# A change to a kernel

A Trainium2 kernel in Tile for eight cores. Each change is traced through the code before it is run; then its result is given, and at the end why.

## The inputs

From the reference program:

~~~python
kernel_name = 'mk_conv_preact_d1_conv_nchw512_2eafdf'
def setup_float32(seed: int = 0):
    np.random.seed(seed)
    _w = jnp.asarray
    def _rec_inputs():
        import jax
        import jax.numpy as jnp
        _gk = jax.random.key(0)
        x = -0.0002928 + 1 * jax.random.normal(jax.random.fold_in(_gk, 1), (8, 512, 32, 32), jnp.float32)
        return x
    x = _rec_inputs()
    def _L0_conv_setup():
        import jax, jax.numpy as jnp
        import numpy as np
        B, C1, C2, N, F, HEADS, E = (8, 512, 512, 2, 32, 4, 0.5)
        C = int(C2 * E)
        HD = C // HEADS
        BN_EPS = 0.001
        def conv2d(x, w, pad):
            return jax.lax.conv_general_dilated(x, w, (1, 1), [(pad, pad), (pad, pad)], dimension_numbers=('NCHW', 'OIHW', 'NCHW'))
        def bn_eval(x, p):
            g, b, m, v = p
            s = (g / jnp.sqrt(v + BN_EPS))[:, None, None]
            return (x - m[:, None, None]) * s + b[:, None, None]
        def cbs(x, w, p, pad):
            return jax.nn.silu(bn_eval(conv2d(x, w, pad), p))
        def bot_attention(x, qkv_w, rw, rh):
            b, c, h, w = x.shape
            hw = h * w
            qkv = conv2d(x, qkv_w, 0).reshape(b, 3, HEADS, HD, hw)
            q, k, v = (qkv[:, 0], qkv[:, 1], qkv[:, 2])
            r = (rw + rh).reshape(1, HEADS, HD, hw)
            logits = jnp.einsum('bhdi,bhdj->bhij', q, k + r) * HD ** (-0.5)
            a = jax.nn.softmax(logits, axis=-1)
            out = jnp.einsum('bhij,bhdj->bhdi', a, v)
            return out.reshape(b, c, h, w)
        key = jax.random.key(0)
        ks = iter(jax.random.split(key, 32))
        def nrm(shape, s=0.05):
            return jax.random.normal(next(ks), shape, jnp.float32) * s
        def bnp(cc):
            return jnp.stack([1.0 + 0.1 * jax.random.normal(next(ks), (cc,), jnp.float32), 0.1 * jax.random.normal(next(ks), (cc,), jnp.float32), 0.1 * jax.random.normal(next(ks), (cc,), jnp.float32), 0.5 + jax.random.uniform(next(ks), (cc,), jnp.float32)])
        return {'x': jax.random.normal(next(ks), (B, C1, F, F), jnp.float32), 'cv1_w': nrm((2 * C, C1, 1, 1)), 'cv1_bn': bnp(2 * C), 'cv2_w': nrm((C2, (2 + N) * C, 1, 1)), 'cv2_bn': bnp(C2), 'm_cv1_w': nrm((N, C, C, 3, 3)), 'm_cv1_bn': jnp.stack([bnp(C) for _ in range(N)]), 'm_qkv_w': nrm((N, 3 * C, C, 1, 1)), 'm_rw': jax.random.normal(next(ks), (N, 1, HEADS, HD, 1, F), jnp.float32), 'm_rh': jax.random.normal(next(ks), (N, 1, HEADS, HD, F, 1), jnp.float32), 'm_cv2_w': nrm((N, C, C, 1, 1)), 'm_cv2_bn': jnp.stack([bnp(C) for _ in range(N)])}
    _L0_conv_all = _L0_conv_setup()
    _L0_conv_in = {k: v for k, v in _L0_conv_all.items() if k in ('cv1_w', 'cv1_bn', 'cv2_w', 'cv2_bn', 'm_cv1_w', 'm_cv1_bn', 'm_qkv_w', 'm_rw', 'm_rh', 'm_cv2_w', 'm_cv2_bn', )}
    del _L0_conv_all
    return {
        "x": x,
        "L0_conv_cv1_w": _L0_conv_in["cv1_w"],
        "L0_conv_cv1_bn": _L0_conv_in["cv1_bn"],
        "L0_conv_cv2_w": _L0_conv_in["cv2_w"],
        "L0_conv_cv2_bn": _L0_conv_in["cv2_bn"],
        "L0_conv_m_cv1_w": _L0_conv_in["m_cv1_w"],
        "L0_conv_m_cv1_bn": _L0_conv_in["m_cv1_bn"],
        "L0_conv_m_qkv_w": _L0_conv_in["m_qkv_w"],
        "L0_conv_m_rw": _L0_conv_in["m_rw"],
        "L0_conv_m_rh": _L0_conv_in["m_rh"],
        "L0_conv_m_cv2_w": _L0_conv_in["m_cv2_w"],
        "L0_conv_m_cv2_bn": _L0_conv_in["m_cv2_bn"],
    }
def setup_inputs():
    return {k: jnp.asarray(v).astype(jnp.bfloat16) for k, v in setup_float32(0).items()}
~~~

## The kernel

This version passes the check below.

~~~python
from contextlib import ExitStack
import concourse.bass as bass
from concourse import mybir
from concourse.libnrt import PhysicalAddress
from concourse.masks import make_identity
from concourse.replica_groups import get_dma_mask_from_physical, logical_to_physical_core_id
BF = mybir.dt.bfloat16
F32 = mybir.dt.float32
ACT = mybir.ActivationFunctionType
ALU = mybir.AluOpType
ENG = mybir.EngineType
GROUPS = [list(range(8))]
def input_shard_spec():
    mesh = ("core_a", "core_b", "hbm")
    return {
        "x": (mesh, None, None, None),
        "L0_conv_m_cv1_w": ("core_a", "core_b", "hbm", None, None),
        "L0_conv_m_qkv_w": ("core_a", "core_b", "hbm", None, None),
        "L0_conv_m_cv2_w": ("core_a", "core_b", "hbm", None, None),
        "L0_conv_cv2_w": (("core_a", "core_b"), "hbm", None, None),
    }
def kernel(tc, ins, outs):
    with ExitStack() as es:
        K(tc, ins, outs[0], es).run()
class K:
    def __init__(self, tc, ins, out, es):
        self.tc, self.nc, self.ins, self.out, self.es = tc, tc.nc, ins, out, es
        pool = lambda name, bufs, **k: es.enter_context(tc.tile_pool(name=name, bufs=bufs, **k))
        self.cp = pool("cp", 1)
        self.pp = pool("pp", 2)
        PS = bass.MemoryType.PSUM
        self.psS = pool("psS", 2, space=PS)
        self.psA = pool("psA", 1, space=PS)
        self.psM = pool("psM", 3, space=PS)
        self.dr = pool("dr", 1, space=bass.MemoryType.DRAM)
    def pS(self, dt=F32, shape=(128, 2, 512)):
        return self.psS.tile(list(shape), dt, name="pS", tag="pS")
    def pA(self):
        return self.psA.tile([128, 4, 65], F32, name="pA", tag="pA")
    def pA_warm(self):
        return self.psA.tile([128, 512], F32, name="pA", tag="pA")
    def pM(self, dt=F32, shape=(128, 512)):
        return self.psM.tile(list(shape), dt, name="pM", tag="pM")
    def load(self):
        nc, cp, ins = self.nc, self.cp, self.ins
        self.x_sb = cp.tile([128, 4, 1024], BF, name="x_sb")
        xv = ins["x"][0].rearrange("(t p) h w -> p t (h w)", p=128)
        self.m1n = m1n = cp.tile([128, 1152], BF, name="m1n", tag="v", bufs=2)
        self.w1n = w1n = cp.tile([128, 4, 512], BF, name="w1n", tag="q", bufs=2)
        self.qkn = qkn = cp.tile([128, 3, 128], BF, name="qkn")
        self.m2n = m2n = cp.tile([128, 128], BF, name="m2n")
        self.c2n = c2n = cp.tile([128, 512], BF, name="c2n", tag="ship", bufs=2)
        self.bnn = bnn = cp.tile([64, 128], BF, name="bnn")
        self.rw = cp.tile([128, 2, 2, 32], BF, name="rw")
        self.rh = cp.tile([128, 2, 2, 32], BF, name="rh")
        nc.sync.dma_start(m1n[:], ins["L0_conv_m_cv1_w"][0].rearrange("o i a b -> o (i a b)"))
        for t in range(4):
            (nc.sync if t % 2 else nc.scalar).dma_start(self.x_sb[:, t], xv[:, t])
        nc.scalar.dma_start(w1n[:], ins["L0_conv_cv1_w"].rearrange("(t p) i a b -> p t (i a b)", p=128))
        nc.sync.dma_start(bnn[0:16], ins["L0_conv_cv1_bn"].rearrange("k (t p) -> (k t) p", p=128))
        nc.sync.dma_start(bnn[16:32], ins["L0_conv_cv2_bn"].rearrange("k (t p) -> (k t) p", p=128))
        nc.sync.dma_start(bnn[32:48], ins["L0_conv_m_cv1_bn"].rearrange("n k (t p) -> (n k t) p", p=128))
        nc.sync.dma_start(bnn[48:64], ins["L0_conv_m_cv2_bn"].rearrange("n k (t p) -> (n k t) p", p=128))
        nc.sync.dma_start(qkn[:], ins["L0_conv_m_qkv_w"][0].rearrange("(j o) i a b -> o j (i a b)", j=3))
        nc.sync.dma_start(m2n[:], ins["L0_conv_m_cv2_w"][0].rearrange("o i a b -> o (i a b)"))
        nc.sync.dma_start(c2n[:], ins["L0_conv_cv2_w"].rearrange("o i a b -> o (i a b)"))
        for n in range(2):
            nc.sync.dma_start(self.rw[:, n], ins["L0_conv_m_rw"][n].rearrange("z (t e) d a b -> (z e d) t (a b)", e=2))
            nc.sync.dma_start(self.rh[:, n], ins["L0_conv_m_rh"][n].rearrange("z (t e) d a b -> (z e d) t (a b)", e=2))
    def warm(self, n):
        for _ in range(n):
            self.nc.tensor.matmul(self.wps[:], self.wz[:, 0:128], self.wz[:], start=True, stop=True)
    def constants(self):
        nc, cp = self.nc, self.cp
        self.RC = cp.tile([128, 64], F32, name="RC")
        self.nrc = 0
        self.late = []
        self.step = 0
        self.ones = cp.tile([128, 16], BF, name="ones")
        nc.vector.memset(self.ones[:], 1.0)
        self.wz = cp.tile([128, 512], BF, name="wz", tag="z")
        nc.vector.memset(self.wz[:], 0.0)
        self.wps = self.pA_warm()
        self.ident = ident = cp.tile([128, 128], BF, name="ident")
        make_identity(nc, ident[:])
        self.gm = gm = cp.tile([128, 128], F32, name="gm", tag="ship", bufs=2)
        nc.gpsimd.memset(gm[:], 1.0 / 16.0)
        gm3 = gm[:].rearrange("p (a b) -> p a b", b=16)
        nc.gpsimd.affine_select(out=gm3, in_=gm3, compare_op=ALU.is_ge, fill=0.0, base=0,
                                pattern=[[-16, 8], [0, 16]], channel_multiplier=1)
        nc.gpsimd.affine_select(out=gm3, in_=gm3, compare_op=ALU.is_ge, fill=0.0, base=15,
                                pattern=[[16, 8], [0, 16]], channel_multiplier=-1)
        self.eps = cp.tile([128, 2], F32, name="eps")
        nc.vector.memset(self.eps[:, 0:1], 1e-5)
        nc.vector.memset(self.eps[:, 1:2], 1e-3)
        self.tiny = cp.tile([128, 1], F32, name="tiny")
        nc.scalar.activation(self.tiny[:], self.eps[:, 0:1], ACT.Sqrt)
        for y in self.yp:
            for r in (0, 33):
                nc.gpsimd.memset(y[:, :, r, :], 0.0)
                nc.gpsimd.memset(y[:, :, 1:33, r], 0.0)
        self.y0 = cp.tile([128, 2, 1024], BF, name="y0")
    def bn_transpose(self):
        self.pbn = self.pS(BF, (128, 64))
        self.nc.tensor.transpose(self.pbn[:], self.bnn[:], self.ident[0:64, 0:64])
    def bn_gather(self):
        nc, cp, pbn = self.nc, self.cp, self.pbn
        self.prm = prm = cp.tile([128, 4, 16], F32, name="prm")
        nc.vector.tensor_copy(prm[:, :, 0:8].rearrange("p k (a t) -> p a k t", a=2),
                              pbn[:, 0:32].rearrange("p (a k t) -> p a k t", a=2, k=4))
        for i in range(2):
            nc.vector.tensor_copy(prm[:, :, 8 + 4 * i:12 + 4 * i].rearrange("p k (n t) -> p n k t", n=2),
                                  pbn[:, 32 + 16 * i:48 + 16 * i].rearrange("p (n k t) -> p n k t", n=2, k=4))
        self.bnt = cp.tile([128, 16], F32, name="bntmp")
        nc.scalar.activation(self.bnt[:], prm[:, 3], ACT.Sqrt, bias=self.eps[:, 1:2])
    def bn_params(self):
        nc, cp = self.nc, self.cp
        g, b, m, v = (self.prm[:, k] for k in range(4))
        self.hs = hs = cp.tile([128, 16], F32, name="hs")
        self.hb = hb = cp.tile([128, 16], F32, name="hb")
        self.fs = fs = cp.tile([128, 16], F32, name="fs")
        self.fb = fb = cp.tile([128, 16], F32, name="fb")
        tmp = self.bnt
        nc.vector.reciprocal(tmp[:], tmp[:])
        nc.vector.tensor_tensor(fs[:], tmp[:], g, op=ALU.mult)
        nc.vector.tensor_tensor(tmp[:], fs[:], m, op=ALU.mult)
        nc.vector.tensor_tensor(fb[:], b, tmp[:], op=ALU.subtract)
        self.ns = ns = cp.tile([128, 16], F32, name="ns")
        nc.gpsimd.tensor_scalar(hs[:], fs[:], 0.5, 0.0, op0=ALU.mult, op1=ALU.add)
        nc.gpsimd.tensor_scalar(ns[:], fs[:], -0.5, 0.0, op0=ALU.mult, op1=ALU.add)
        nc.gpsimd.tensor_scalar(hb[:], fb[:], 0.5, 0.0, op0=ALU.mult, op1=ALU.add)
    def wino_weights(self):
        nc, pp = self.nc, self.pp
        w = self.m1n[:].rearrange("o (i a b) -> o b a i", a=3, b=3)
        t = pp.tile([128, 3, 128], F32, name="P", tag="P", bufs=5)
        self.u12 = u = pp.tile([128, 2, 3, 128], BF, name="P", tag="P", bufs=5)
        nc.gpsimd.tensor_tensor(t[:], w[:, 0], w[:, 2], op=ALU.add)
        nc.gpsimd.tensor_tensor(u[:, 0], t[:], w[:, 1], op=ALU.add)
        nc.gpsimd.tensor_tensor(u[:, 1], t[:], w[:, 1], op=ALU.subtract)
    def prep_weights(self, i):
        nc = self.nc
        if i == 0:
            w = self.m1n[:].rearrange("o (i a b) -> o b a i", a=3, b=3)
            blocks = [w[:, b, a] for b in (0, 2) for a in range(3)]
        elif i == 1:
            blocks = [self.u12[:, b, a] for b in range(2) for a in range(3)]
        else:
            blocks = [self.qkn[:, j] for j in range(3)] + [self.m2n[:]] + [self.c2n[:, 128 * k:128 * k + 128] for k in range(4)]
        nb = len(blocks)
        pw = self.pS(BF, (128, 16, 128))
        for b in range(nb):
            nc.tensor.transpose(pw[:, b], blocks[b], self.ident[:])
        if i == 1:
            nc.scalar.mul(self.mine[i], pw[:, 0:nb], 0.5)
        else:
            nc.scalar.copy(self.mine[i], pw[:, 0:nb])
    def send_weights(self, i):
        cc, every = self.cc, self.every
        inc = cc.remote_dma_broadcast_einops(every[i][:], self.mine[i].rearrange("p a b -> p (a b)"),
                                             remote_sem=cc.sems[i], repeat="R p f -> S p R f")
        return inc
    def w_conv(self, n, kt, j, dy, m):
        i, half = (0, j // 3) if j in (0, 3) else (1, j - 1)
        c = 128 * (3 * half + dy)
        return self.every[i][:, 4 * n + 2 * m + kt, c:c + 128]
    def w_qk(self, n, kt, j, m):
        ot = 2 * j + m
        return self.every[2][:, 4 * n + 2 * (ot // 3) + kt, 128 * (ot % 3):128 * (ot % 3) + 128]
    def w_v(self, n, kt):
        return self.every[2][:, 4 * n + 2 + kt, 128:384]
    def w_m2(self, n, kt, m):
        return self.every[2][:, 4 * n + 2 * m + kt, 384:512]
    def w_c2(self, kt, m):
        c = 512 + 128 * (kt % 4)
        return self.every[2][:, 2 * m + kt // 4, c:c + 128]
    def cv1_weights(self, kt):
        nc = self.nc
        pw = self.pM(BF, (128, 512))
        for ot in range(4):
            nc.tensor.transpose(pw[:, 128 * ot:128 * ot + 128], self.w1n[:, ot, 128 * kt:128 * kt + 128], self.ident[:])
        nc.scalar.copy(self.w1T[:, kt], pw[:])
    def gn_stats(self):
        nc, cp, x_sb = self.nc, self.cp, self.x_sb
        st = cp.tile([128, 3, 2, 6], F32, name="st")
        self.mv = mv = cp.tile([128, 4, 2], F32, name="mv")
        junk = cp.tile([128, 1024], BF, name="junk", tag="rr")
        self.sq = sq = cp.tile([128, 4], F32, name="sq")
        for t in (0, 1, 2):
            for h in range(2):
                nc.vector.bn_stats(st[:, t, h], x_sb[:, t, 512 * h:512 * h + 512])
            nc.vector.bn_aggr(mv[:, t], st[:, t].rearrange("p a b -> p (a b)"))
        nc.scalar.activation(junk[:], x_sb[:, 3], ACT.Identity, scale=1.0 / 1024, accum_out=mv[:, 3, 0:1])
        nc.scalar.activation(junk[:], x_sb[:, 3], ACT.Square, scale=1.0 / 32, accum_out=mv[:, 3, 1:2])
        nc.vector.tensor_mul(sq[:, 0:3], mv[:, 0:3, 0], mv[:, 0:3, 0])
        nc.vector.tensor_add(mv[:, 0:3, 1], mv[:, 0:3, 1], sq[:, 0:3])
    def gn_groups_mm(self):
        mv = self.mv
        self.pg = pg = self.pS(F32, (128, 4, 2))
        self.nc.tensor.matmul(pg[:].rearrange("p a b -> p (a b)"), self.gm[:], mv[:].rearrange("p a b -> p (a b)"), start=True, stop=True)
    def gn_groups(self):
        nc, cp = self.nc, self.cp
        sq, pg = self.sq, self.pg
        gst = cp.tile([128, 4, 2], F32, name="gst")
        self.gsc = gsc = cp.tile([128, 4], F32, name="gsc")
        self.gbi = gbi = cp.tile([128, 4], F32, name="gbi")
        nc.vector.tensor_copy(gst[:], pg[:])
        nc.vector.tensor_mul(sq[:], gst[:, :, 0], gst[:, :, 0])
        nc.vector.tensor_sub(gsc[:], gst[:, :, 1], sq[:])
        nc.scalar.activation(gsc[:], gsc[:], ACT.Sqrt, bias=self.eps[:, 0:1])
        self.bn_gather()
        nc.vector.reciprocal(gsc[:], gsc[:])
        nc.vector.scalar_tensor_tensor(gbi[:], gst[:, :, 0], -1.0, gsc[:], op0=ALU.mult, op1=ALU.mult)
    def gn_apply(self):
        nc = self.nc
        gsc, gbi = self.gsc, self.gbi
        self.xn = self.cp.tile([128, 4, 1024], BF, name="xn", tag="xn")
        for t in range(4):
            nc.vector.tensor_scalar(self.xn[:, t], self.x_sb[:, t], gsc[:, t:t + 1], gbi[:, t:t + 1], op0=ALU.mult, op1=ALU.add)
    def silu_act(self, dst, p, slot, key=None, folded=False):
        sc, bi = (2.0, 0.0) if folded else (self.fs[:, slot:slot + 1], self.fb[:, slot:slot + 1])
        self.nc.scalar.activation(dst, p, ACT.Silu, bias=bi, scale=sc)
    def silu(self, dst, p, slot, key=None, folded=False, slow=False):
        nc = self.nc
        n = 1
        for s in p.shape[1:]:
            n *= s
        self.flush(3)
        T = self.pp.tile([128, 512], F32, name="T", tag="T", bufs=6)
        v = lambda t: t[:, 0:n] if len(dst.shape) == 2 else t[:, 0:n].rearrange("p (r w) -> p r w", w=32)
        h = p
        if not folded:
            H = self.pp.tile([128, 512], F32, name="H", tag="H", bufs=3)
            nc.vector.tensor_scalar(H[:, 0:n], p, self.hs[:, slot:slot + 1], self.hb[:, slot:slot + 1], op0=ALU.mult, op1=ALU.add)
            h = v(H)
        stages = [lambda: nc.scalar.activation(T[:, 0:n], p if folded else H[:, 0:n], ACT.Tanh),
                  lambda: nc.vector.scalar_tensor_tensor(dst, v(T), 1.0, h, op0=ALU.add, op1=ALU.mult)]
        self.push(key, stages, slow)
    def silu2(self, dst, p, slot, extra, key=None, act=False, pool=False, part=None, slow=False):
        nc = self.nc
        Z = self.pp.tile([128, 2, 256], BF, name="Z", tag="Z", bufs=2)
        z = Z[:] if len(dst.shape) == 3 else Z[:].rearrange("p k (r w) -> p k r w", w=32)
        if act:
            for m in range(2):
                nc.scalar.activation(Z[:, m], p[:, m], ACT.Silu, bias=self.fb[:, slot + m:slot + m + 1], scale=self.fs[:, slot + m:slot + m + 1])
            nc.vector.tensor_tensor(dst, extra, z, op=ALU.add)
            return
        self.flush(3)
        T = self.pp.tile([128, 512], F32, name="T", tag="T", bufs=6)
        H = self.pp.tile([128, 512], F32, name="H", tag="H", bufs=3)
        for m in range(2):
            sc, bi = self.hs[:, slot + m:slot + m + 1], self.hb[:, slot + m:slot + m + 1]
            if part is None:
                nc.vector.tensor_scalar(H[:, 256 * m:256 * m + 256], p[:, m], sc, bi, op0=ALU.mult, op1=ALU.add)
            else:
                nc.vector.scalar_tensor_tensor(H[:, 256 * m:256 * m + 256], p[:, m], sc, part[:, m], op0=ALU.mult, op1=ALU.add)
        def finish():
            nc.vector.scalar_tensor_tensor(Z[:].rearrange("p k f -> p (k f)"), T[:], 1.0, H[:], op0=ALU.add, op1=ALU.mult)
            (nc.gpsimd if pool else nc.vector).tensor_tensor(dst, extra, z, op=ALU.add)
        self.push(key, [lambda: nc.scalar.activation(T[:], H[:], ACT.Tanh), finish], slow)
    def push(self, key, stages, slow):
        if not slow:
            stages.pop(0)()
        self.late.append((key, self.step, stages))
    def flush(self, keep=0):
        while len(self.late) > keep:
            for f in self.late.pop(0)[2]:
                f()
    def need(self, *keys):
        for x in self.late:
            if x[0] in keys:
                for f in x[2]:
                    f()
        self.late = [x for x in self.late if x[0] not in keys]
    def age(self):
        for x in self.late:
            if x[1] < self.step:
                x[2].pop(0)()
        self.late = [x for x in self.late if x[2]]
    def inner(self, i, k, r0, nr):
        return self.yp[i][:, k, 1 + r0:1 + r0 + nr, 1:33]
    def cv1(self, m, h):
        nc = self.nc
        p = self.pM()[:] if m < 2 or h else self.pS()[:, 0]
        for kt in range(4):
            nc.tensor.matmul(p, self.w1T[:, kt, 128 * m:128 * m + 128], self.xn[:, kt, 512 * h:512 * h + 512],
                             start=kt == 0, stop=kt == 3)
        if m < 2:
            self.silu(self.y0[:, m, 512 * h:512 * h + 512], p, m, key=f"c{h}", slow=True)
        else:
            self.silu_act(self.inner(0, m - 2, 16 * h, 16), p.rearrange("p (r w) -> p r w", w=32), m)
    def vtrans(self, n, r0, nr, kt=slice(0, 2), eng=("v", "v", "g", "g")):
        self.need(*(f"y{b}" for b in range(max(r0 - 1, 0) // 8, (r0 + nr - 2) // 8 + 1)))
        e = {"v": self.nc.vector, "g": self.nc.gpsimd}
        y = self.yp[n]
        d = [y[:, kt, r0:r0 + nr, k:k + 31:2] for k in range(4)]
        for g, j, x0, x1, op in zip(eng, (1, 2, 0, 3), (1, 2, 0, 1), (2, 1, 2, 3), (ALU.add,) + (ALU.subtract,) * 3):
            e[g].tensor_tensor(self.V[:, kt, j, r0:r0 + nr], d[x0], d[x1], op=op)
    def conv_half(self, c, pair):
        nc, pp = self.nc, self.pp
        n, m, r0, nr, silu = c["arg"]
        k = 16 * nr
        slot = 8 + 2 * n + m
        sc, nsc, bi = (t[:, slot:slot + 1] for t in (self.hs, self.ns, self.hb))
        p = c[pair] = self.pM()[:]
        for half, j in enumerate(pair):
            i = 0
            for kt in range(2):
                for dy in range(3):
                    nc.tensor.matmul(p[:, half * k:half * k + k], self.w_conv(n, kt, j, dy, m), self.V[:, kt, j, dy + r0:dy + r0 + nr],
                                     start=i == 0, stop=i == 5)
                    i += 1
        if pair == (1, 2):
            C = pp.tile([128, 256], F32, name="C", tag="C")
            T = c["T"] = pp.tile([128, 512], F32, name="T", tag="T", bufs=6)
            ev, od = (T[:, 0:2 * k].rearrange("p (a b) -> p b a", b=2)[:, i] for i in range(2))
            nc.vector.tensor_scalar(C[:, 0:k], p[:, 0:k], sc, bi, op0=ALU.mult, op1=ALU.add)
            nc.vector.scalar_tensor_tensor(ev, p[:, k:2 * k], sc, C[:, 0:k], op0=ALU.mult, op1=ALU.add)
            nc.vector.scalar_tensor_tensor(od, p[:, k:2 * k], nsc, C[:, 0:k], op0=ALU.mult, op1=ALU.add)
        if len(c) == 4:
            T, p = c["T"], c[0, 3]
            ev, od = (T[:, 0:2 * k].rearrange("p (a b) -> p b a", b=2)[:, i] for i in range(2))
            nc.vector.scalar_tensor_tensor(ev, p[:, 0:k], sc, ev, op0=ALU.mult, op1=ALU.add)
            nc.vector.scalar_tensor_tensor(od, p[:, k:2 * k], nsc, od, op0=ALU.mult, op1=ALU.add)
            silu(self.z[:, m, 32 * r0:32 * (r0 + nr)], T[:, 0:2 * k], slot, key="z", folded=True)
    def conv(self, n, m, r0, nr, silu):
        c = {"arg": (n, m, r0, nr, silu)}
        self.conv_half(c, (1, 2))
        self.conv_half(c, (0, 3))
    def new_z(self):
        self.z = self.cp.tile([128, 2, 1024], BF, name="z", tag="z")
    def new_part(self):
        self.part = self.cp.tile([128, 4, 4, 256], BF, name="part", tag="xn")
    def layer_tiles(self, n):
        cp, nc = self.cp, self.nc
        self.q = cp.tile([128, 2, 1024], BF, name="q", tag="q", bufs=2)
        self.kr = cp.tile([128, 2, 1024], BF, name="kr", tag="kr", bufs=2)
        self.v = cp.tile([128, 8, 4, 65], BF, name="v", tag="v", bufs=2)
        self.rr = cp.tile([128, 2, 32, 32], BF, name="rr", tag="rr")
        nc.gpsimd.memset(self.v[:, :, :, 64:65], 1.0)
        for k in range(2):
            nc.gpsimd.tensor_tensor(self.rr[:, k], self.rw[:, n, k].unsqueeze(1).to_broadcast([128, 32, 32]),
                                    self.rh[:, n, k].unsqueeze(2).to_broadcast([128, 32, 32]), op=ALU.add)
    def qk(self, n, h, j, m, act=False):
        self.need("z")
        nc = self.nc
        if n == 1 and self.new:
            (self.q, self.kr, self.v), self.new = self.new, None
        hs = slice(512 * h, 512 * h + 512)
        p = self.pM()
        for kt in range(2):
            nc.tensor.matmul(p[:], self.w_qk(n, kt, j, m), self.z[:, kt, hs], start=kt == 0, stop=kt == 1)
        if j == 1:
            nc.vector.tensor_tensor(self.kr[:, m, hs], p[:], self.rr[:, m].rearrange("p a b -> p (a b)")[:, hs], op=ALU.add)
        elif act:
            nc.scalar.copy(self.q[:, m, hs], p[:])
        else:
            nc.vector.tensor_copy(self.q[:, m, hs], p[:])
    def vproj(self, n, h, jg, act=False):
        self.need("z")
        nc = self.nc
        p = self.pM(F32, (128, 2, 256))
        j0 = 4 * h + 2 * jg
        for jj in range(2):
            for kt in range(2):
                nc.tensor.matmul(p[:, jj], self.z[:, kt, 128 * (j0 + jj):128 * (j0 + jj) + 128], self.w_v(n, kt),
                                 start=kt == 0, stop=kt == 1)
        (nc.scalar.copy if act else nc.vector.tensor_copy)(self.v[:, j0:j0 + 2, :, 0:64], p[:].rearrange("p a (h d) -> p a h d", d=64))
    def S(self, b, hp, u):
        nc = self.nc
        s = self.pS()
        for w in range(2):
            jt = 2 * u + w
            for e in range(2):
                nc.tensor.matmul(s[:, e, 256 * w:256 * w + 256], self.kr[64 * e:64 * e + 64, hp, 128 * jt:128 * jt + 128],
                                 self.q[64 * e:64 * e + 64, hp, 256 * b:256 * b + 256], start=True, stop=True)
        key = (b, hp, u // 2)
        if u % 2 == 0:
            self.P[key] = self.pp.tile([128, 2, 2, 512], BF, name="P", tag="P", bufs=5)
        nc.scalar.activation(self.P[key][:, u % 2], s[:], ACT.Exp, scale=0.125)
    def AV(self, b, hp, u):
        nc = self.nc
        if u == 0:
            self.a = self.pA()
        a, P = self.a, self.P[(b, hp, u // 2)]
        for w in range(2):
            jt = 2 * u + w
            for e in range(2):
                for it in range(2):
                    g, c = 2 * e + it, 256 * w + 128 * it
                    nc.tensor.matmul(a[:, g], P[:, u % 2, e, c:c + 128], self.v[:, jt, 2 * hp + e],
                                     start=jt == 0 and g == 0, stop=jt == 7 and g == 3)
        if u == 3:
            if hp == 0:
                self.P[(b,)] = self.pp.tile([128, 2, 256], BF, name="o", tag="o")
            rc = self.RC[:, self.nrc:self.nrc + 4]
            self.nrc += 4
            nc.vector.reciprocal(rc, a[:, :, 64])
            ov = self.P[(b,)][:, :, 128 * hp:128 * hp + 128].rearrange("p t (e d) -> p e t d", d=64)
            av = a[:, :, 0:64].rearrange("p (e t) d -> p e t d", e=2)
            rv = rc.rearrange("p (e t) -> p e t", e=2).unsqueeze(3).to_broadcast([128, 2, 2, 64])
            nc.vector.tensor_tensor(ov, av, rv, op=ALU.mult)
    def proj_t(self, b, act=False):
        nc = self.nc
        c0, nn = self.blocks[b]
        o = self.P[(b,)]
        ao = self.P[(b,)] = self.pp.tile([128, 2, 256], BF, name="a", tag="a")
        pt = self.pM(BF, (128, 2, 256))
        for ct in range(2):
            for it in range(nn // 128):
                nc.tensor.transpose(pt[:, ct, 128 * it:128 * it + 128], o[:, it, 128 * ct:128 * ct + 128], self.ident[:])
        (nc.scalar.copy if act else nc.vector.tensor_copy)(ao[:], pt[:])
    def proj_m(self, n, b, last=False, pool=False):
        nc = self.nc
        c0, nn = self.blocks[b]
        r0, nr = c0 // 32, nn // 32
        if n == 1 and b == 0:
            self.y3 = self.cp.tile([128, 2, 1024], BF, name="y3", tag="z")
        p = self.pM(F32, (128, 2, 256))
        for m in range(2):
            for kt in range(2):
                nc.tensor.matmul(p[:, m], self.w_m2(n, kt, m), self.P[(b,)][:, kt, 0:nn], start=kt == 0, stop=kt == 1)
        dst = self.yp[1][:, :, 1 + r0:1 + r0 + nr, 1:33] if n == 0 else self.y3[:, :, c0:c0 + nn].rearrange("p k (r w) -> p k r w", w=32)
        self.silu2(dst, p, 12 + 2 * n, self.yp[n][:, :, 1 + r0:1 + r0 + nr, 1:33], key=f"w{b}" if n else f"y{b}", act=last, pool=pool)
    def cv2_rhs(self, kt, c0, nn):
        if kt < 2:
            return self.y0[:, kt, c0:c0 + nn]
        if kt < 6:
            return self.inner((kt - 2) // 2, kt % 2, c0 // 32, nn // 32)
        return self.y3[:, kt - 6, c0:c0 + nn]
    def cv2_part(self, b, k):
        self.need(f"c{b // 2}", f"y{b}")
        nc = self.nc
        c0, nn = self.blocks[b]
        p = self.pM(F32, (128, 2, 256))
        for m in range(2):
            for kt in range(6):
                nc.tensor.matmul(p[:, m], self.w_c2(kt, 2 * k + m), self.cv2_rhs(kt, c0, nn), start=kt == 0, stop=kt == 5)
        if b == 3:
            nc.vector.tensor_copy(self.part[:, b, 2 * k:2 * k + 2], p[:])
            return
        for m in range(2):
            slot = 4 + 2 * k + m
            nc.vector.tensor_scalar(self.part[:, b, 2 * k + m], p[:, m], self.hs[:, slot:slot + 1], self.hb[:, slot:slot + 1],
                                    op0=ALU.mult, op1=ALU.add)
    def cv2(self, b, k, act=False, part=False, pool=True):
        self.need(f"c{b // 2}", f"y{b}", f"w{b}")
        nc = self.nc
        if k == 0:
            self.ship_sb[b] = self.cp.tile([128, 4, 256], BF, name="ship", tag="ship", bufs=2)
        c0, nn = self.blocks[b]
        p = self.pM(F32, (128, 2, 256))
        raw = part and b == 3
        if raw:
            nc.tensor.matmul(p[:].rearrange("p k f -> p (k f)"), self.ident[:], self.part[:, b, 2 * k:2 * k + 2].rearrange("p k f -> p (k f)"),
                             start=True, stop=False)
        for m in range(2):
            for kt in range(6 if part else 0, 8):
                nc.tensor.matmul(p[:, m], self.w_c2(kt, 2 * k + m), self.cv2_rhs(kt, c0, nn), start=kt == (6 if part and not raw else 0), stop=kt == 7 and (m == 1 or not raw))
        self.silu2(self.ship_sb[b][:, 2 * k:2 * k + 2], p, 4 + 2 * k, self.x_sb[:, 2 * k:2 * k + 2, c0:c0 + nn], key=f"out{b}", act=act, pool=pool, slow=pool and b > 0,
                   part=self.part[:, b, 2 * k:2 * k + 2] if part and not raw else None)
    def ship(self, b, m0, m1, sem):
        self.need(f"out{b}")
        tc, nc, cc = self.tc, self.nc, self.cc
        c0, nn = self.blocks[b]
        phys = logical_to_physical_core_id
        total = sum(get_dma_mask_from_physical(phys(r), phys(0)).bit_count() for r in range(1, 8))
        ov = self.out.rearrange("r (t p) h w -> p r t (h w)", p=128)
        gat = self.gat[b]
        f0, f1 = m0 * nn, m1 * nn
        sb = self.ship_sb[b]
        for arm in tc.SwitchCoreId([ENG.Pool, ENG.SP], n=128):
            r = arm.logical % 8
            if r:
                tgt = phys(arm.logical - r)
                pa = PhysicalAddress.from_phys(tgt, node_id=arm.pa.node_id)
                cc.remote_dma(gat[r - 1][:, f0:f1] if b < 1 else gat[:, r - 1, f0:f1], sb[:, m0:m1].rearrange("p t f -> p (t f)"), remote_sem=sem, pid=pa.pnc, routing_id=pa.rid,
                              dma_engine_mask=get_dma_mask_from_physical(arm.pa.phys, tgt))
            else:
                cols = slice(c0, c0 + nn)
                nc.sync.dma_start(ov[:, 0, m0:m1, cols], sb[:, m0:m1])
                gv = gat[:].rearrange("r p f -> p r f") if b < 1 else gat[:]
                cc.wait_inc(sem, total, acquire=[gat[:, :, f0:f1]])
                for m in range(m0, m1):
                    nc.sync.dma_start(ov[:, 1:8, m, cols], gv[:, :, m * nn:m * nn + nn])
    def run(self):
        tc, nc, cp = self.tc, self.nc, self.cp
        self.every = [cp.tile([128, 8, n * 128], BF, name=f"every{i}") for i, n in enumerate((6, 6, 8))]
        self.V = cp.tile([128, 2, 4, 34, 16], BF, name="V")
        mine = cp.tile([128, 20, 128], BF, name="mine", tag="kr", bufs=2)
        self.mine = [mine[:, 0:6], mine[:, 6:12], mine[:, 12:20]]
        self.flags = cp.tile([16, 8, 1], F32, name="flags")
        self.gat = [self.dr.tile([7, 128, 1024], BF, name=f"gat{b}") for b in range(1)] + [cp.tile([128, 7, 1024], BF, name=f"gat{b}") for b in range(1, 4)]
        self.blocks = [(256 * b, 256) for b in range(4)]
        self.yp = [cp.tile([128, 2, 34, 34], BF, name=f"yp{i}") for i in range(2)]
        order = {ENG.Pool, ENG.SP, ENG.PE}
        with ExitStack() as es:
            with tc.manual_schedule(engines=order | {ENG.Activation, ENG.DVE}):
                self.load()
                self.cc = es.enter_context(tc.collective(
                    replica_groups=GROUPS, sems=9,
                    shared_outs=[e[:] for e in self.every] + [g[:] for g in self.gat] + [self.flags[:]]))
                self.start()
            with tc.manual_schedule(engines=order | {ENG.Activation, ENG.DVE}):
                self.run_layers()
        unsafe = self.nc.values_load(self.any_flag[0:1, 0:1])
        with tc.If(unsafe != 0):
            with tc.collective(replica_groups=GROUPS, sems=5, shared_outs=[g[:] for g in self.gat]) as self.cc:
                self.redo()
    def start(self):
        nc, cc = self.nc, self.cc
        self.constants()
        self.w1T = self.cp.tile([128, 4, 512], BF, name="w1T", tag="v", bufs=2)
        self.warm(7)
        self.wino_weights()
        self.prep_weights(0)
        incs = [self.send_weights(0)]
        self.gn_stats()
        self.warm(5)
        self.prep_weights(1)
        self.gn_groups_mm()
        incs.append(self.send_weights(1))
        self.bn_transpose()
        self.gn_groups()
        for kt in range(4):
            self.cv1_weights(kt)
        nc.scalar.activation(self.tiny[:], self.bnt[:, 0:1], ACT.Silu)
        self.gn_apply()
        self.warm(3)
        self.bn_params()
        for m in (2, 3):
            for h in range(2):
                self.cv1(m, h)
                kt = slice(m - 2, m - 1)
                if h == 0:
                    self.vtrans(0, 0, 17, kt, "vvvg")
                else:
                    self.vtrans(0, 17, 17, kt, "vvgg" if m == 2 else "vvvg")
        self.prep_weights(2)
        incs.append(self.send_weights(2))
        self.layer_tiles(0)
        for i in range(3):
            cc.wait_inc(cc.sems[i], incs[i], acquire=[self.every[i][:]])
    def check_sums(self):
        nc, cp, cc = self.nc, self.cp, self.cc
        assert self.nrc == 64
        ok = cp.tile([128, 64], F32, name="ok")
        okm = cp.tile([128, 1], BF, name="okm")
        nc.vector.tensor_scalar(ok[:], self.RC[:], 1e-30, 1.0, op0=ALU.is_ge, op1=ALU.mult)
        nc.vector.scalar_tensor_tensor(ok[:], self.RC[:], 1e30, ok[:], op0=ALU.is_le, op1=ALU.mult)
        nc.vector.tensor_reduce(okm[:], ok[:], op=ALU.min, axis=mybir.AxisListType.X)
        p = self.pS(F32, (16, 1))
        nc.tensor.matmul(p[:], self.ones[:], okm[:], start=True, stop=True)
        flag = cp.tile([16, 1], F32, name="flag")
        nc.vector.tensor_scalar(flag[:], p[:], 127.5, 1.0, op0=ALU.is_lt, op1=ALU.mult)
        inc = cc.remote_dma_broadcast_einops(self.flags[:], flag[:], remote_sem=cc.sems[8], repeat="R p f -> S p R f")
        cc.wait_inc(cc.sems[8], inc, acquire=[self.flags[:]])
        self.any_flag = cp.tile([16, 1], mybir.dt.int32, name="any_flag")
        nc.vector.tensor_reduce(self.any_flag[:], self.flags[:, :, 0], op=ALU.max, axis=mybir.AxisListType.X)
    def attend_max(self, b):
        nc, pp = self.nc, self.pp
        c0, nn = self.blocks[b]
        o = self.P[(b,)] = pp.tile([128, nn // 128, 256], BF, name="o", tag="o")
        for h in range(4):
            hp, e = h // 2, h % 2
            rows = slice(64 * e, 64 * e + 64)
            for it in range(nn // 128):
                s = self.pS()
                for j in range(2):
                    nc.tensor.matmul(s[:, j], self.q[rows, hp, c0 + 128 * it:c0 + 128 * it + 128],
                                     self.kr[rows, hp, 512 * j:512 * j + 512], start=True, stop=True)
                mx = pp.tile([128, 1], F32, name="mx", tag="mx")
                sm = pp.tile([128, 1], F32, name="sm", tag="sm")
                nc.vector.tensor_reduce(mx[:], s[:].rearrange("p a b -> p (a b)"), op=ALU.max, axis=mybir.AxisListType.X)
                nc.vector.tensor_scalar(mx[:], mx[:], -0.125, 0.0, op0=ALU.mult, op1=ALU.add)
                w = pp.tile([128, 1024], BF, name="P", tag="P", bufs=5)
                wt = pp.tile([128, 8, 128], BF, name="P", tag="P", bufs=5)
                nc.scalar.activation(w[:], s[:].rearrange("p a b -> p (a b)"), ACT.Exp, bias=mx[:], scale=0.125, accum_out=sm[:])
                pt = self.pM(BF, (128, 8, 128))
                for jt in range(8):
                    nc.tensor.transpose(pt[:, jt], w[:, 128 * jt:128 * jt + 128], self.ident[:])
                nc.vector.tensor_copy(wt[:], pt[:])
                a = self.pA()
                for jt in range(8):
                    nc.tensor.matmul(a[:, 0, 0:64], wt[:, jt], self.v[:, jt, h, 0:64], start=jt == 0, stop=jt == 7)
                nc.vector.reciprocal(sm[:], sm[:])
                nc.vector.tensor_scalar(o[:, it, 64 * h:64 * h + 64], a[:, 0, 0:64], sm[:], 0.0, op0=ALU.mult, op1=ALU.add)
    def redo(self):
        self.cc.wait_entry_barrier(synchronizes=[g[:] for g in self.gat])
        for n in range(2):
            self.layer_tiles(n)
            self.P = {}
            self.new_z()
            self.vtrans(n, 0, 34)
            for m in range(2):
                for r0 in (0, 16):
                    self.conv(n, m, r0, 16, self.silu)
            for h in range(2):
                for m in range(2):
                    self.qk(n, h, 0, m)
                    self.qk(n, h, 1, m)
                    self.vproj(n, h, m)
            for b in range(4):
                self.attend_max(b)
                self.proj_t(b)
                self.proj_m(n, b)
        for b in range(4):
            for k in range(2):
                self.cv2(b, k)
            self.ship(b, 0, 4, self.cc.sems[b])
    ORDER = [(b, hp, w) for w in (0, 2) for b in (0, 1) for hp in (0, 1)] + [(b, hp, w) for b in (2, 3) for hp in (0, 1) for w in (0, 2)]
    AVS = {4: [(0, 0, 0)], 5: [(0, 0, 2), (0, 1, 0)], 6: [(0, 1, 2), (1, 0, 0)], 7: [(1, 0, 2), (1, 1, 0)], 8: [(1, 1, 2)]}
    AVS.update({9 + i: [(2 + i // 4, i // 2 % 2, 2 * (i % 2))] for i in range(8)})
    def steps(self, i0, i1, fill):
        for i in range(i0, i1):
            self.step += 1
            avs = list(self.AVS.get(i, ()))
            todo = list(fill.get(i, ())) + ["a"] * 2
            if "S0" not in todo:
                todo[0:0] = ["S0", "S1"]
            for f in todo:
                if f in ("S0", "S1"):
                    if i < 16:
                        b, hp, u = self.ORDER[i]
                        self.S(b, hp, u + (f == "S1"))
                    if f == "S1":
                        self.age()
                elif f != "a":
                    f()
                elif avs:
                    b, hp, u = avs.pop(0)
                    self.AV(b, hp, u)
                    self.AV(b, hp, u + 1)
    def next_layer(self, n):
        old = self.q, self.kr, self.v
        self.layer_tiles(n)
        self.new = self.q, self.kr, self.v
        self.q, self.kr, self.v = old
    def run_layers(self):
        cc, cp = self.cc, self.cp
        L = lambda f, *a, **k: (lambda: f(*a, **k))
        QK, VP, T, M = (lambda *a, f=f, **k: L(f, *a, **k) for f in (self.qk, self.vproj, self.proj_t, self.proj_m))
        CV1, PART, CV2, VT = (lambda *a, f=f, **k: L(f, *a, **k) for f in (self.cv1, self.cv2_part, self.cv2, self.vtrans))
        SHIP = lambda b: L(self.ship, b, 0, 4, cc.sems[3 + b])
        def XY(n, m, r0, nr):
            c = {"arg": (n, m, r0, nr, self.silu)}
            return L(self.conv_half, c, (1, 2)), L(self.conv_half, c, (0, 3))
        self.new_z()
        self.P = {}
        self.conv(0, 0, 0, 16, self.silu_act)
        self.conv(0, 1, 0, 16, self.silu_act)
        X0, Y0 = XY(0, 0, 16, 16)
        X1, Y1 = XY(0, 1, 16, 16)
        U0, W0 = XY(1, 0, 0, 15)
        U1, W1 = XY(1, 1, 0, 15)
        E0, F0 = XY(1, 0, 15, 8)
        E1, F1 = XY(1, 1, 15, 8)
        X0()
        self.qk(0, 0, 1, 0)
        self.qk(0, 0, 0, 0, act=True)
        a, s0, s1 = "a", "S0", "S1"
        self.steps(0, 17, {
            0: [QK(0, 0, 1, 1), QK(0, 0, 0, 1), Y0],
            1: [X1, VP(0, 0, 0)],
            2: [Y1],
            3: [CV1(0, 0), VP(0, 0, 1), QK(0, 1, 1, 0), QK(0, 1, 1, 1)],
            4: [a, VP(0, 1, 0), VP(0, 1, 1), QK(0, 1, 0, 0)],
            5: [a, QK(0, 1, 0, 1), a],
            6: [a, CV1(1, 0), T(0), a],
            7: [a, M(0, 0), a],
            8: [a, CV1(0, 1), T(1)],
            9: [s0, M(0, 1), s1, a, CV1(1, 1)],
            10: [VT(1, 0, 17, eng="vvgg"), a, L(self.next_layer, 1), self.new_part, PART(0, 0), self.new_z, U0],
            11: [a, W0],
            12: [a, U1, T(2, act=True)],
            13: [s0, M(0, 2), s1, a, W1, VT(1, 17, 8, eng="vvgg")],
            14: [a, PART(0, 1), E0],
            15: [F0, a, E1, F1],
            16: [a, PART(2, 0), T(3), QK(1, 0, 1, 0), QK(1, 0, 0, 0, act=True)]})
        self.ship_sb = {}
        old, self.P = self.P, {}
        def last_proj():
            new, self.P = self.P, old
            self.proj_m(0, 3)
            self.P = new
        X0, Y0 = XY(1, 0, 23, 9)
        X1, Y1 = XY(1, 1, 23, 9)
        self.steps(0, 17, {
            0: [QK(1, 0, 1, 1), QK(1, 0, 0, 1, act=True), last_proj, VP(1, 0, 0)],
            1: [VT(1, 25, 9, eng="vvgg"), VP(1, 0, 1), PART(2, 1)],
            2: [X0, Y0, X1, Y1],
            3: [PART(3, 0), QK(1, 1, 1, 0), QK(1, 1, 1, 1)],
            4: [a, VP(1, 1, 0), VP(1, 1, 1), QK(1, 1, 0, 0)],
            5: [a, QK(1, 1, 0, 1), a],
            6: [a, PART(3, 1), a, T(0)],
            7: [a, M(1, 0), a],
            8: [a, T(1), CV2(0, 0, part=True)],
            9: [M(1, 1), a, CV2(0, 1, part=True)],
            10: [a, PART(1, 0)],
            11: [SHIP(0), a, CV2(1, 0, part=True)],
            12: [a, CV2(1, 1), T(2, act=True)],
            13: [SHIP(1), s0, M(1, 2), s1, a],
            14: [a, CV2(2, 0, part=True, pool=False)],
            15: [CV2(2, 1, part=True, pool=False), s0, s1, a, SHIP(2)],
            16: [a, T(3)]})
        self.proj_m(1, 3, last=True)
        for k in range(2):
            self.cv2(3, k, act=True, part=True, pool=False)
            self.ship(3, 2 * k, 2 * k + 2, cc.sems[6 + k])
        self.check_sums()
~~~

## The check

Each version is built for the chip and then run in the instruction-level simulator with its race detector on. The run must end, and the outputs must be finite and agree with the reference within bounds. A version can fail by a data race, a semaphore race, a deadlock, NaN or inf, wrong values, a read of memory that it has not written, or a refusal by the build. The simulator fills memory that was never written with NaN and refuses most reads of bytes that still belong to an earlier tile. Tile gives a tile its slot at its first write; tiles of one tag take their slots in the order in which the code first writes them, while other ready work may be reordered; a deadlock over slots is found when the kernel is built. The race detector takes semaphore waits and drains, with what follows from them, as order. Queue order serves between TensorE's matmuls and transposes, except in the row-tile case below; on another engine it does not order a compute instruction's write after an earlier compute instruction's read, whatever the distance. It also counts as data races, when nothing orders them, two engines on one PSUM bank and 32-partition quadrant, reads included; two matmuls from different row tiles of one tiling mode into one bank and quadrant; and two Pool instructions in which different Q7 cores both read or both write the same 16 partitions, the cores being counted from each operand's start partition. A wait on an engine's compute instruction covers its earlier compute instructions. Most reads of SBUF or PSUM bytes last written under another tensor's name are refused, padding included.

## Change 1, to the kernel above

~~~diff
--- before.py
+++ after.py
@@ -456,10 +456,10 @@
         for m in range(2):
             for kt in range(6 if part else 0, 8):
                 nc.tensor.matmul(p[:, m], self.w_c2(kt, 2 * k + m), self.cv2_rhs(kt, c0, nn), start=kt == (6 if part and not raw else 0), stop=kt == 7 and (m == 1 or not raw))
-        self.silu2(self.ship_sb[b][:, 2 * k:2 * k + 2], p, 4 + 2 * k, self.x_sb[:, 2 * k:2 * k + 2, c0:c0 + nn], key=f"out{b}", act=act, pool=pool, slow=pool and b > 0,
+        self.silu2(self.ship_sb[b][:, 2 * k:2 * k + 2], p, 4 + 2 * k, self.x_sb[:, 2 * k:2 * k + 2, c0:c0 + nn], key=f"out{b}{k}", act=act, pool=pool, slow=pool and b > 0 and k == 0,
                    part=self.part[:, b, 2 * k:2 * k + 2] if part and not raw else None)
     def ship(self, b, m0, m1, sem):
-        self.need(f"out{b}")
+        self.need(*(f"out{b}{k}" for k in range(m0 // 2, m1 // 2)))
         tc, nc, cc = self.tc, self.nc, self.cc
         c0, nn = self.blocks[b]
         phys = logical_to_physical_core_id
@@ -497,7 +497,7 @@
             with tc.manual_schedule(engines=order | {ENG.Activation, ENG.DVE}):
                 self.load()
                 self.cc = es.enter_context(tc.collective(
-                    replica_groups=GROUPS, sems=9,
+                    replica_groups=GROUPS, sems=10,
                     shared_outs=[e[:] for e in self.every] + [g[:] for g in self.gat] + [self.flags[:]]))
                 self.start()
             with tc.manual_schedule(engines=order | {ENG.Activation, ENG.DVE}):
@@ -641,6 +641,7 @@
         QK, VP, T, M = (lambda *a, f=f, **k: L(f, *a, **k) for f in (self.qk, self.vproj, self.proj_t, self.proj_m))
         CV1, PART, CV2, VT = (lambda *a, f=f, **k: L(f, *a, **k) for f in (self.cv1, self.cv2_part, self.cv2, self.vtrans))
         SHIP = lambda b: L(self.ship, b, 0, 4, cc.sems[3 + b])
+        HALF = lambda k: L(self.ship, 2, 2 * k, 2 * k + 2, cc.sems[(5, 9)[k]])
         def XY(n, m, r0, nr):
             c = {"arg": (n, m, r0, nr, self.silu)}
             return L(self.conv_half, c, (1, 2)), L(self.conv_half, c, (0, 3))
@@ -692,15 +693,15 @@
             4: [a, VP(1, 1, 0), VP(1, 1, 1), QK(1, 1, 0, 0)],
             5: [a, QK(1, 1, 0, 1), a],
             6: [a, PART(3, 1), a, T(0)],
-            7: [a, M(1, 0), a],
+            7: [a, M(1, 0), PART(1, 0), a],
             8: [a, T(1), CV2(0, 0, part=True)],
             9: [M(1, 1), a, CV2(0, 1, part=True)],
-            10: [a, PART(1, 0)],
-            11: [SHIP(0), a, CV2(1, 0, part=True)],
-            12: [a, CV2(1, 1), T(2, act=True)],
-            13: [SHIP(1), s0, M(1, 2), s1, a],
+            10: [a, CV2(1, 0, part=True)],
+            11: [SHIP(0), a, CV2(1, 1)],
+            12: [a, SHIP(1), T(2, act=True)],
+            13: [s0, M(1, 2), s1, a],
             14: [a, CV2(2, 0, part=True, pool=False)],
-            15: [CV2(2, 1, part=True, pool=False), s0, s1, a, SHIP(2)],
+            15: [CV2(2, 1, part=True, pool=False), s0, s1, HALF(0), a, HALF(1)],
             16: [a, T(3)]})
         self.proj_m(1, 3, last=True)
         for k in range(2):
~~~

### Trace

1. The diff in order.
 - `cv2`: the key becomes `out{b}{k}`, and `slow` holds only for `k == 0`. This touches the `late` list and the tags T, H, Z and ship.
 - `ship`: `need` takes the keys for `range(m0 // 2, m1 // 2)`.
 - `sems=9` becomes `sems=10`.
 - `HALF(k)` ships block 2 in halves on `sems[5]` and `sems[9]`.
 - Second schedule: `PART(1, 0)` moves from step 10 to step 7, `CV2(1, 0)` from 11 to 10, `CV2(1, 1)` from 12 to 11, and `SHIP(1)` from 13 to 12. `SHIP(2)` becomes `HALF(0), a, HALF(1)`.

2. Keys. Does every `ship` call name the keys that its bytes were pushed under?
 - `ship(b, 0, 4)` gives range(0, 2), so out{b}0 and out{b}1.
 - `HALF(0)` is `ship(2, 0, 2)`, range(0, 1), so out20. `HALF(1)` is `ship(2, 2, 4)`, range(1, 2), so out21.
 - The tail `ship(3, 2 * k, 2 * k + 2)` gives out30, then out31. Those `cv2` calls have `act=True`, which writes `dst` at once and returns without a push, so an empty match is right.
 - `redo` calls `self.ship(b, 0, 4, ...)`, which names both keys.
 - No other place asks for an "out" key, and the digits cannot collide because b and k are one digit each. No bytes are shipped before their finish is emitted.

3. `late` run by hand in the second `steps`. Can an item be waiting for its finish when its H slot (3) or T slot (6) is wanted? `age` runs at S1 and pops one stage of items from earlier steps.
 - Step 7: `M(1, 0)` pushes w0, with tanh emitted at once.
 - Step 8: `age` finishes w0. `CV2(0, 0)` pushes out00; b is 0, so it is not slow.
 - Step 9: `age` finishes out00. `M(1, 1)` pushes w1, `CV2(0, 1)` pushes out01.
 - Step 10: `age` finishes both. `CV2(1, 0)` pushes out10 slow, with two stages.
 - Step 11: `age` emits the tanh of out10. `SHIP(0)` finds nothing left to do. `CV2(1, 1)` has `k == 1`, so its tanh is emitted now and out11 holds only its finish.
 - Step 12: `age` finishes out10, then out11; after an `a`, `SHIP(1)`.
 - Step 13: `M(1, 2)` pushes w2, before S1 of the same step; `x[1] < self.step` leaves it.
 - Step 14: w2 finishes. `CV2(2, 0, part=True, pool=False)` pushes out20.
 - Step 15: `CV2(2, 1)` pushes out21; S1 finishes out20 only. `HALF(0)` needs nothing more; `HALF(1)` emits the finish of out21.
 At most two items wait at once, so three H slots suffice in the fixed order of the DVE.

4. Could `age` pop the wrong stage of out11, whose list is shorter? `push` runs `stages.pop(0)()` for the non-slow item, so the list is [finish]; the pop at step 12 runs `finish`, after the Tanh wrote T. The T bytes are therefore written before they are read.

5. `PART(1, 0)` at step 7. Are its inputs and target ready? It reads `y0` columns 256–511 (key c0, since 1 // 2 = 0), and block 1 of `yp[0]` and `yp[1]`. `y0` half 0 comes from `CV1(0, 0)` and `CV1(1, 0)` at steps 3 and 6 of the first schedule; block 1 of `yp[1]` comes from `M(0, 1)` at its step 9. The first schedule has aged all of these out.
 Does kt reach 6 or 7, where the unwritten block 1 of `y3` lies? `for kt in range(6)` stops at 5. The write goes to `self.part[:, 1, 0:2]`, in a tile made by `new_part` in the first schedule.

6. The readers of that part. `CV2(1, 0, part=True)` at step 10 runs kt 6 and 7 with `start` at 6, then combines with `part[:, m]`, which PART scaled and biased at step 7. It also needs `y3` block 1: `M(1, 1)` at step 9 pushes w1, finished by step 10's `age`, and `need(..., f"w{b}")` guards it besides. `CV2(1, 1)` has no part and runs kt 0 to 7 with `start` at 0, so it reads no missing `part[:, 1, 2:4]`.

7. PSUM. Every moved `PART` and `CV2` call takes one `pM` tile, fills it and emits its DVE evacuation before returning: `tensor_scalar` in PART, `tensor_scalar` or `scalar_tensor_tensor` in `silu2`. At step 7, `M(1, 0)` evacuates its tile into H before PART takes one. Three slots in rotation never hold a tile whose reader comes after a later claim. Groups m=0 and m=1 share a bank, but each finishes before the next starts. The Trainium skill's PSUM page says a `first_mm` clears bits and leaves data, so finished sums of m=0 survive the start of m=1.

8. Attention order. Step 12's `a` is (2, 1, 2), and it still precedes `T(2, act=True)`. Step 15's `a`, (3, 1, 0), lies between the halves but after S0 and S1, as before. Step 7 still issues (1, 0, 2) then (1, 1, 0). The P tiles keep their order.

9. Ship slots: c2n, gm, ship0, ship1, ship2, ship3 on two slots. ship2 is first written by the finish of out20 at step 15 and needs ship0's reads, issued at step 11. ship3 needs ship1's reads, from step 12. Both sends precede their waiters in code.
 Can core 0's `wait_inc` close a cycle? Its senders await nothing from core 0 between the weight broadcasts and the flags, and flags follow every ship. So that wait ends.

10. `HALF`. The second half is written by the DVE into `sb[:, 2:4]` while the first transfer reads `sb[:, 0:2]`; these are disjoint columns. In `gat[2]` the spans are 0–512 and 512–1024, each under its own `acquire=[gat[:, :, f0:f1]]`. Output rows m = 0, 1 then 2, 3 go out exactly once.
 Semaphores: 0–2 weights, 3–5 ships, 6–7 block 3, 8 flags, 9 new. Index 9 fits ten and has no other user. The DMA page warns against two transfers in flight sharing a semaphore; the halves do not share. `total` counts mask bits per sender, and each half is one `remote_dma` with the same mask, so the count does not depend on size.

11. `redo`. No `age` runs there, and scheduling is not manual. For b ≥ 1, `cv2(b, 1)` now emits its tanh ahead of the deferred tanh of `cv2(b, 0)`. T is first written in that emitted order, and both finishes run in list order at `need`. This defers less than formerly and waits on nothing new. `sems=5` there covers indices 0–3.

12. Weighing. No tile shape or space total changes, and each moved read has its writer earlier under the same name. The riskiest new access is the remote read of `ship_sb[2][:, 2:4]` in `HALF(1)`, in the same step as its push; `self.need(*(f"out{b}{k}" ...))` closes it by emitting the finish of out21. How the collective hands out a tenth semaphore is not printed. The forecast is that the version passes.

Verdict before the run: it passes the check (chance of passing: 91 in 100).

### Result

The version deadlocked.

~~~text
concourse.bass_interp.DeadlockException: Deadlock detected!
Tile H_6278 (needed by I-6279, InstTensorScalarPtr from kernel.py::253) is waiting for a slot of tag 'H' (without tag= or offset=, a tile's tag is its name) of pool 'pp' (bufs=3); all of that tag's slots are held by H_5701, H_5968, H_6256.
Tile pM_6761 (needed by I-6762, InstMatmult from kernel.py::458) is waiting for a slot of tag 'pM' (without tag= or offset=, a tile's tag is its name) of pool 'psM' (bufs=3); all of that tag's slots are held by pM_6259, pM_6499, pM_6521.
If the tiles on a line above must be live at the same time, raise bufs= for their tag or give some of them another tag.
Core 0, ins I-6280, InstTensorScalarPtr from kernel.py::253 deadlocked waiting for instruction I-6279, InstTensorScalarPtr from kernel.py::253 to start in instruction I-6280
Core 0, ins I-6281, InstActivation from kernel.py::259 deadlocked waiting for instruction I-6279, InstTensorScalarPtr from kernel.py::253 to complete in instruction I-6281
Core 0, ins I-6281, InstActivation from kernel.py::259 deadlocked waiting for instruction I-6280, InstTensorScalarPtr from kernel.py::253 to complete in instruction I-6281
Core 0, ins I-6282, InstActivation from kernel.py::259 deadlocked waiting for instruction I-6281, InstActivation from kernel.py::259 to start in instruction I-6282
Core 0, ins I-6283, InstTensorScalarPtr from kernel.py::257 deadlocked waiting for instruction I-6282, InstActivation from kernel.py::259 to complete in instruction I-6283
Core 0, ins I-6284, InstTensorTensor from kernel.py::258 deadlocked waiting for instruction I-6283, InstTensorScalarPtr from kernel.py::257 to complete in instruction I-6284
Core 0, ins I-6285, InstTensorScalarPtr from kernel.py::257 deadlocked waiting for instruction I-6280, InstTensorScalarPtr from kernel.py::253 to complete in instruction I-6285
[cut]
~~~

## Trying a fix

H_6278 is the H of `cv2(1, 1)` in `redo`. After `proj_m(1, 3)`, `late` holds w0 to w3; block 0 finishes w0 and w1, so H_5701 and H_5968 are likely w2's and w3's, and H_6256 is out10's. `slow=... and k == 0` makes out11's Tanh, I-6281, precede out10's, I-6282. T's first writes keep that order, so I-6282 waits for I-6281, which waits for H_6278. No holder can release: out10 lacks its Tanh, and the finish of w2 or w3 takes a Z after out10's, I-6283. The pM line is the queue behind it; the message is cut. One repair is a free H there. Flushing before the tail's loop supplies it and keeps the schedule's new `slow`; elsewhere `age` emits out10's Tanh first.

~~~diff
--- before.py
+++ after.py
@@ -604,4 +604,5 @@
                 self.proj_t(b)
                 self.proj_m(n, b)
+        self.flush()
         for b in range(4):
             for k in range(2):
~~~

With `late` empty before the loop, each block of `redo` has at most two H tiles in use at once, so out11's H has a slot and both Tanh instructions can run in their T order. The flush emits finishes of w0 to w3 earlier, in list order, with all inputs already emitted; it takes no space. The remaining risk is a second fault in the moved main schedule or in the half sends that this deadlock hid. Chance of passing: 87 in 100.

The patched version passed the check.

The run confirms that emptying `late` before the tail loop of `redo` removes the stop, and that the moved steps and both half sends pass; the patched version was not run on a chip. It cures the fault for the check. The change stays whole; what is given up is the finishes of w1 to w3 being emitted among the `cv2` calls of `redo`. The finish of w0 keeps its place, since `need` in `cv2(0, 0)` emitted it first in any case; the try's "w0 to w3 earlier" holds for w1 to w3 only. Deferring the `k == 1` call there too would be another place, and was not tried.

## Why change 1 failed

The check's rule on tags decides: tiles of one tag are first written in code order, here for T and Z, even where other ready work may be reordered. `self.flush(3)` gave no help, since it emits nothing at exactly three pending items. In the kernel before the change both calls for one block deferred their Tanh, so the first call's Tanh and finish preceded the second's Tanh and could free a slot. The printed lines show the three H holders and the wait of I-6282 for I-6281. That the two older holders are w2's and w3's, and that their finishes stand behind out10's in Z, is worked out from the code; the printed part of the message does not show it.

On a chip. The build stops while the instructions are being ordered, so no program exists and nothing reaches a chip.

The trace in hindsight. Step 11 went wrong. It noted that in `redo` "T is first written in that emitted order", with the second call's Tanh ahead of the first's, and then closed with "waits on nothing new". The swap itself was the new wait. Step 12's forecast that the version passes fell with it.

No H count was made for `redo`. Step 3 counted only the second schedule, where `age` drains the list, and its "three H slots suffice" does not carry over.

Counting the pushes of the four `proj_m(1, b)` calls and of the `cv2` calls after them against what `need` and `flush(3)` remove would have shown three slots of three in use at `cv2(1, 1)`. Following Z's first writes would then have shown that neither waiting w finish could go first. The patched version empties the list before that point.

To carry over. When a change makes one of two deferred calls issue a stage earlier, list for every caller, rarely taken branches included, the tiles still held at that point. Then check each tag's first-write order for a release that now stands behind the claim needing it.
